# A change to a kernel

A Trainium2 kernel in raw Bass. Each change is traced through the code before it is run; then its result is given, and at the end why.

## The inputs

From the reference program:

~~~python
kernel_name = 'mk_gps_d2_gnn_r16_07cff4'
~~~

The reference program's inputs, by name, type and shape:

~~~text
x: float32 [3125, 256]
src: int32 [50000]
dst: int32 [50000]
L0_gnn_weight: float32 [256, 256]
L0_gnn_attn_l: float32 [4, 64]
L0_gnn_attn_r: float32 [4, 64]
L0_mix_w_qkv: float32 [768, 256, 5]
L0_mix_bn_gamma: float32 [768]
L0_mix_bn_beta: float32 [768]
L0_mix_w_dw: float32 [768, 1, 5]
L0_mix_w_pw: float32 [768, 32, 1]
L0_mix_w_res: float32 [256, 512, 1]
L0_mix_b_res: float32 [256]
L0_ffn_W_gat: float32 [256, 16]
L0_ffn_att_src: float32 [4, 4]
L0_ffn_att_dst: float32 [4, 4]
L0_ffn_b_gat: float32 [16]
L0_ffn_ln_gamma: float32 [16]
L0_ffn_ln_beta: float32 [16]
L0_ffn_W1: float32 [4, 256, 512]
L0_ffn_b1: float32 [4, 512]
L0_ffn_W2: float32 [4, 512, 256]
L0_ffn_b2: float32 [4, 256]
L0_ffn_edge_index: int32 [2, 65536]
L1_gnn_W_w: float32 [256, 256]
L1_gnn_W_b: float32 [256]
L1_gnn_a: float32 [256]
L1_mix_Wq: float32 [256, 256]
L1_mix_bq: float32 [256]
L1_mix_Wk: float32 [256, 256]
L1_mix_bk: float32 [256]
L1_mix_Wv: float32 [256, 256]
L1_mix_bv: float32 [256]
L1_mix_Wo: float32 [256, 256]
L1_mix_bo: float32 [256]
L1_mix_W1: float32 [256, 1024]
L1_mix_b1: float32 [1024]
L1_mix_W2: float32 [1024, 256]
L1_mix_b2: float32 [256]
L1_mix_ln1_g: float32 [256]
L1_mix_ln1_b: float32 [256]
L1_mix_ln2_g: float32 [256]
L1_mix_ln2_b: float32 [256]
L1_ffn_Wr: float32 [256, 8]
L1_ffn_W1s: float32 [256, 1024]
L1_ffn_b1s: float32 [1024]
L1_ffn_W2s: float32 [1024, 256]
L1_ffn_b2s: float32 [256]
L1_ffn_W1p: float32 [8, 256, 1024]
L1_ffn_b1p: float32 [8, 1024]
L1_ffn_W2p: float32 [8, 1024, 256]
L1_ffn_b2p: float32 [8, 256]
~~~

## The kernel

This version passes the check below. Parts that the changes do not touch are left out, as marked.

~~~python
import math
import numpy as np
import concourse.bass as bass
from concourse import mybir
from contextlib import ExitStack
FP32 = mybir.dt.float32
FP16 = mybir.dt.float16
BF16 = mybir.dt.bfloat16
I32 = mybir.dt.int32
ALU = mybir.AluOpType
ACT = mybir.ActivationFunctionType
AX = mybir.AxisListType
N = 3125
P = 125
NT = N // P
D = 256
# ... lines 17 to 19 left out
BIG = 1e30
# ... lines 21 to 35 left out
    def sem(self, name):
        self.sems.append(self.nc.alloc_semaphore(name))
        return self.sems[-1]
    def sb(self, name, shape, dt=FP32):
        return self.scope.enter_context(self.nc.sbuf_tensor(name, shape, dt))
    def dram(self, name, shape, dt=FP32):
        return self.nc.dram_tensor(name, shape, dt).ap()
class Stage:
    def __init__(self, m):
        self.m = m
    def __enter__(self):
        self.outer, self.m.scope = self.m.scope, ExitStack()
        self.sems, self.m.sems = self.m.sems, []
        return self
    def __exit__(self, *a):
        self.m.scope.close()
        self.m.scope = self.outer
        self.m.nc.clear_and_free_semaphores(self.m.sems)
        self.m.nc.all_engine_barrier()
        self.m.sems = self.sems
# ... lines 56 to 60 left out
        lo = self.used
# ... lines 62 to 69 left out
        self.sem, self.all = m.sem(name), 0
# ... lines 71 to 78 left out
    for rows in (slice(0, WHOLE), slice(WHOLE, P)):
# ... lines 80 to 102 left out
    m.XA = m.sb("X", [128, NT * D])
    m.X = m.XA[:P, :]
    m.ident = m.sb("ident", [128, 128])
    m.ps = [m.keep.enter_context(nc.psum_tensor(f"bank{i}", [128, 512], FP32)) for i in range(8)]
# ... lines 107 to 109 left out
        def _(pool):
            pool.memset(m.ident[:, :], 0.0)
            pool.drain()
            pool.affine_select(out=m.ident[:, :], in_=m.ident[:, :], compare_op=ALU.not_equal, fill=1.0,
                               base=0, pattern=[[-1, 128]], channel_multiplier=1)
            pool.drain()
LAG = 3
def turn_tiles(m, block, tag, ready, first=None, product=None):
    turned, moved = m.sem(tag + "_turned"), m.sem(tag + "_moved")
    xt = m.XT[:, :].rearrange("p (k n) -> p k n", k=K2)
    @block.tensor
    def _(pe):
        def body(t, j):
            pe.wait_ge(ready, t + 1)
            pe.wait_ge(moved, t + 1)
            for k in range(K2):
                last = pe.transpose(m.ps[j][:, k * P:(k + 1) * P], m.XN[:, bass.ds(t * D + k * 128, 128)],
                                    m.ident[:P, :P])
            last.then_inc(turned, 1)
            if product is not None and t >= LAG:
                multiply(t - LAG)
        def multiply(t):
            pe.wait_ge(moved, t + 5)
            product.multiply(pe, t)
        tiles_written_out(NT, 4, body)
        if product is not None:
            for t in range(NT - LAG, NT):
                multiply(t)
    @block.scalar
    def _(act):
        act.sem_inc(moved, 4)
        if first is not None:
            first(act)
        def body(t, j):
            act.wait_ge(turned, t + 1)
            act.copy(xt[:, :, at(t, P)],
                     m.ps[j][:, 0:K2 * P].rearrange("p (k n) -> p k n", k=K2)).then_inc(moved, 1)
        if product is None:
            tiles(act, NT, 4, body)
        else:
            product.start(act)
            for t in range(NT + LAG + 1):
                if t < NT:
                    body(t, t % 4)
                if t > LAG:
                    product.keep(act, t - LAG - 1)
# ... lines 156 to 200 left out
            def _(dve):
                tiles(dve, NT, 5, lambda t, j: dve.bn_stats(st[:, at(t, 6)], m.X[:, at(t, D)]))
                dve.drain()
                moments(dve, s3, mean[:, :], var[:, :], tmp[:, :], D).then_inc(var_ready, 1)
                if product is not None:
                    product.prepare(dve)
                dve.wait_ge(std_ready, 1)
                dve.reciprocal(rstd[:, :], var[:, :])
                dve.drain()
                tiles(dve, NT, 5, lambda t, j: dve.tensor_scalar(
                    m.XN[:, at(t, D)], m.X[:, at(t, D)], mean[:, at(t, 1)], rstd[:, at(t, 1)],
                    ALU.subtract, ALU.mult).then_inc(normed, 1))
                if product is not None:
                    product.after(dve)
            if product is not None:
                @block.sync
                def _(sp):
                    product.load(sp)
                    product.store(sp)
                @block.gpsimd
                def _(pool):
                    product.beside(pool, normed)
# ... lines 223 to 226 left out
class Gnn0Nodes:
    H, C = 4, 64
# ... lines 229 to 238 left out
        self.logits = m.sb("g0_logits", [P, NT, 2 * self.H])
# ... lines 240 to 245 left out
        m, H = self.m, self.H
        rows = m.XN[:, :].rearrange("p (t d) -> p t d", d=D)
# ... lines 248 to 255 left out
        w, att, prod, H = self.w, self.att, self.prod, self.H
# ... lines 257 to 277 left out
        bank = m.ps[4 + t % 4]
# ... lines 279 to 282 left out
class Gnn0Edges:
    H, C, PART = 4, 64, 5
    def __init__(self, m, near):
        H, C = self.H, self.C
# ... lines 287 to 295 left out
        self.rows = [m.sem(f"g0_rows{g}") for g in range(self.parts)]
# ... lines 297 to 312 left out
    def logits(self, dve, g):
        ts = self.of(g)
        e, tot = self.e[:, ts, :], self.tot[:, ts]
        dve.wait_ge(self.rows[g], 16 * 2 * self.PART)
        dve.tensor_tensor(e, self.al[:, ts, :], self.near[:, ts, D:], ALU.add)
        dve.drain()
        dve.scalar_tensor_tensor(e, e, 0.01, e, ALU.mult, ALU.max)
        dve.drain()
        dve.tensor_reduce(tot, e, AX.X, ALU.max)
        dve.drain()
        dve.tensor_tensor(e, e, self.heads_wide(g), ALU.subtract).then_inc(self.e_ready, 1)
# ... lines 324 to 328 left out
        m, H, C, ts = self.m, self.H, self.C, self.of(g)
# ... lines 330 to 354 left out
        self.var_ready, self.root, self.ratio, self.logged, self.scaled = (
            m.sem("l0_" + x) for x in ("var_ready", "root", "ratio", "logged", "scaled"))
# ... lines 357 to 445 left out
    turned, moved, made, copied, var_ready, std_ready, affine = (
        m.sem("q0_" + x) for x in ("turned", "moved", "made", "copied", "var_ready", "std_ready", "affine"))
# ... lines 448 to 451 left out
        def _(sp):
            nodes.load(sp)
            edges.load(sp)
            loads(sp, wq[:, :, :], io["w_qkv_t"].rearrange("(k p) o -> p k o", p=128))
            loads(sp, gb[:, 0, :], io["L0_mix_bn_gamma_cols"])
            loads(sp, gb[:, 1, :], io["L0_mix_bn_beta_cols"])
            nodes.store(sp)
        @block.gpsimd
        def _(pool):
            placing.send(pool, 30)
            pool.wait_ge(nodes.w_ready, 1)
            pool.wait_ge(nodes.stored.sem, nodes.stored.all)
            edges.gather(pool)
# ... lines 465 to 565 left out
def mix0_attention(m, routes, placing):
    nc, io = m.nc, m.io
    G = 4
# ... lines 569 to 597 left out
        def _(sp):
            sp.wait_ge(zeroed, 1)
            for a in range(4):
                loads(sp, pw[32 * a:32 * a + 32, :, 32 * a:32 * a + 32],
                      io["w_pw_t"].rearrange("i (j a c) -> i j a c", a=4, c=32)[:, :, a, :])
            loads(sp, dw[:, :], io["w_dw_mid_cols"])
            loads(sp, wres[:, :, :], io["w_res_t"].rearrange("(k p) d -> p k d", p=128))
            loads(sp, bres[:, :], io["L0_mix_b_res"].partition_broadcast(P))
            routes.clear(sp)
        n_loads = 16 * (4 + 3)
        @block.gpsimd
        def _(pool):
            pool.memset(pw[:, :, :], 0.0).then_inc(zeroed, 1)
            placing.send(pool, 128)
# ... lines 612 to 781 left out
        self.tag, self.read, self.cols = tag, read, cols
        self.key_room = m.sb(tag + "_key", [128, read])
        self.other_room = m.sb(tag + "_other", [128, read], I32)
        self.key, self.other = self.key_room[:, 0:cols], self.other_room[:, 0:cols]
# ... lines 786 to 789 left out
        self.m, self.ed = m, ed
# ... lines 791 to 798 left out
    def rows(self):
        return self.table.rearrange("(p c) one -> p (c one)", p=128)
# ... lines 801 to 808 left out
        lo, hi = self.known * BC, blocks * BC
# ... lines 810 to 837 left out
    last = dve.scalar_tensor_tensor(r, q, -float(cols), pos, ALU.mult, ALU.add)
# ... lines 839 to 843 left out
    m.high = m.sb("high", [128, 128])
    m.ones = m.sb("ones", [128, 512])
# ... lines 846 to 873 left out
    def __init__(self, m, ed, key_in, other_in, line_in, sb, H, placing=None):
        self.placing, self.off = placing, 0 if placing is None else placing.BLOCKS
        self.m, self.ed, self.key_in, self.other_in, self.line_in = m, ed, key_in, other_in, line_in
        cols, tag = ed.cols, ed.tag
        self.cols, self.nb = cols, cols // BC
# ... lines 879 to 883 left out
        self.H = H
# ... lines 885 to 891 left out
        self.pick = sb(tag + "_pick", [128, BC, KB])
# ... lines 893 to 905 left out
        self.hi = [halves[:, i * 1024:i * 1024 + 512].rearrange("p (t b) -> p t b", b=KB) for i in range(2)]
        self.lo = [halves[:, i * 1024 + 512:(i + 1) * 1024].rearrange("p (t b) -> p t b", b=KB) for i in range(2)]
# ... lines 908 to 977 left out
        ed, cols = self.ed, self.cols
# ... lines 979 to 1027 left out
        before = self.H3[:, at(t, BC), :]
# ... lines 1029 to 1036 left out
        done = dve.tensor_reduce(self.pos[:, at(t, BC)], self.pick[:, :, :], AX.X, ALU.add)
# ... lines 1038 to 1041 left out
        cols = self.cols
# ... lines 1043 to 1073 left out
        m, ed, cols = self.m, self.ed, self.cols
# ... lines 1075 to 1099 left out
        m, nb = self.m, self.nb
# ... lines 1101 to 1142 left out
        bank = self.m.ps[g]
# ... lines 1144 to 1207 left out
        self.m, self.ed, self.key_in, self.other_in, self.line_in = m, ed, key_in, other_in, line_in
        cols, tag = ed.read, ed.tag
        self.cols, self.nb = ed.cols, cols // BC
# ... lines 1211 to 1215 left out
        both = sb(tag + "_within", [128, 2, BC * KB], FP16)
# ... lines 1217 to 1223 left out
        self.pick = flat_far[:, 1536:1536 + 2 * BC * KB].bitcast(FP32).rearrange("p (c b) -> p c b", b=KB)
# ... lines 1225 to 1228 left out
        self.high, self.rest = ([sb(f"{tag}_{x}{i}", [128, KB], FP16) for i in range(2)] for x in ("high", "rest"))
# ... lines 1230 to 1279 left out
        t, use = self.block_of(n)
# ... lines 1281 to 1284 left out
        ed, cols = self.ed, self.ed.read
# ... lines 1286 to 1341 left out
        now, high, rest = self.now[:, :], self.high[t % 2][:, :], self.rest[t % 2][:, :]
# ... lines 1343 to 1361 left out
        nb = self.nb
# ... lines 1363 to 1403 left out
        m, nb = self.m, self.nb
# ... lines 1405 to 1438 left out
        before, kind = divmod(t * self.USES + use - 2, self.USES)
# ... lines 1440 to 1455 left out
        bank = self.bank(t, g + 1)
# ... lines 1457 to 1481 left out
        m, cols = self.m, self.cols
# ... lines 1483 to 1504 left out
        nb = self.nb
# ... lines 1506 to 1538 left out
class RowsByProducts:
    BLOCKS, GROUP = 4, 4
    def __init__(self, m, ed, G, W, first, saved, place):
        self.saved = saved
        self.m, self.ed, self.G, self.W, self.first = m, ed, G, W, first
        self.n = self.BLOCKS * BC
        self.lo = ed.cols - self.n
# ... lines 1546 to 1549 left out
        self.turned = [place(f"gp_turned{i}", [128, self.GROUP * 128]) for i in range(2)]
        self.part = [place(f"gp_part{i}", [128, NT * W]) for i in range(2)]
        self.bank = m.ps[6]
# ... lines 1553 to 1566 left out
        row = lambda n: self.m.row16[:, 0:n].rearrange("p (e two) -> p e two", two=2).unsqueeze(1).broadcast_to((128, BC, n // 2, 2))
# ... lines 1568 to 1571 left out
        b, W = c // BC, self.W
        part = self.part[c % 2]
# ... lines 1574 to 1624 left out
            def _(sp):
                placing.clear(sp)
                s.sync(sp, lambda sp: x_loaded.nodes(sp, m.X[:, :].rearrange("p (t d) -> p t d", d=D),
                                                     m.io["x"].rearrange("(t p) d -> p t d", p=P)))
                sp.wait_ge(x_loaded.sem, x_loaded.all)
            @block.gpsimd
            def _(pool):
                placing.first(pool)
                for t in range(3):
                    placing.learn(pool, s.pos, t + 1)
                    placing.send(pool, BC)
                placing.learn(pool, s.pos, placing.BLOCKS)
                placing.send(pool, 66)
            @block.vector
            def _(dve):
                s.vector(dve)
            @block.tensor
            def _(pe):
                s.tensor(pe)
            @block.scalar
            def _(act):
                s.scalar(act)
def nodes_of(table, lo=0):
# ... lines 1648 to 1650 left out
        self.H = H
# ... lines 1652 to 1654 left out
        self.lo = m.sb(tag + "_lo", [P, NT])
        self.hi = m.sb(tag + "_hi", [P, NT])
        self.has = m.sb(tag + "_has", [P, NT])
class SpreadLogits:
    def __init__(self, m, tag, ed, sp_, table, logits):
        H, cols = sp_.H, ed.cols
        self.m, self.ed, self.sp_, self.table, self.logits = m, ed, sp_, table, logits
# ... lines 1662 to 1669 left out
        self.loads, self.rows, self.back = (Loads(m, tag + x) for x in ("_bounds_loaded", "_rows_placed", "_raw_loaded"))
        self.cleared, self.goal_ready, self.idx_ready, self.own_sem = (
            m.sem(tag + x) for x in ("_cleared", "_goal_ready", "_idx_ready", "_own"))
# ... lines 1673 to 1678 left out
    def clear(self, sp):
        zeros = self.m.zero16[:, 0:512].bitcast(FP32)
        sp.dma_start(self.placed.rearrange("(p a b) h -> p a (b h)", p=128, a=self.ed.cols * self.sp_.H // 256),
                     zeros.unsqueeze(1).broadcast_to((128, self.ed.cols * self.sp_.H // 256, 256))).then_inc(self.cleared, 16)
# ... lines 1683 to 1685 left out
    def first_own(self, pool):
        pool.wait_ge(self.idx_ready, 1)
        pool.indirect_dma_start(out=self.own[:, :], out_offset=None, in_=self.table,
                                in_offset=bass.IndirectOffsetOnAxis(ap=self.first_i[:, :], axis=0)
                                ).then_inc(self.own_sem, 16)
    def place(self, pool, n, kept=None):
        for t in range(self.sent, self.sent + n):
            if kept is not None:
                pool.wait_ge(kept, t + 5)
            pool.indirect_dma_start(out=self.placed,
                                    out_offset=bass.IndirectOffsetOnAxis(ap=self.dst_i[:, t:t + 1], axis=0),
# ... lines 1697 to 1699 left out
    def goals(self, dve):
        sp_, dst, E = self.sp_, self.dst, 128 * self.ed.cols
# ... lines 1702 to 1713 left out
    def positions(self, dve):
        sp_, ed, cols, first = self.sp_, self.ed, self.ed.cols, self.first
# ... lines 1716 to 1718 left out
        dve.drain().then_inc(self.idx_ready, 1)
# ... lines 1720 to 1727 left out
    def spread(self, dve):
        sp_ = self.sp_
        dve.wait_ge(self.back.sem, 16)
# ... lines 1731 to 1735 left out
def join_nodes(m, tag, ed, sp_, H, F, GT, last, result, r_stored, add_nodes, own_e=None, early=None, late=None, then=None):
    nc, cols = m.nc, ed.cols
    HF = H * F
    W = HF + 2 * H
    NG = NT // GT
    per_bank = min(512 // (W + 1), GT)
    in_bank = lambda t: (t // per_bank % 8, t % per_bank * (W + 1))
    with Stage(m):
        early, late = early or m.sb, late or m.sb
        dg = early(tag + "_dg", [128, H + 1, 128])
        mask = early(tag + "_mask", [128, 128])
        neg = early(tag + "_neg", [128, 128])
        a = early(tag + "_a", [128, H, 128])
        wt = dg[:, 0:H, :]
        wtt = a
        row = m.sb(tag + "_row", [128, W + 1])
        node = m.sb(tag + "_node", [128, P])
        final = m.sb(tag + "_final", [128, 1])
# ... lines 1754 to 1761 stand in the diff
         logits_ready, weights) = (m.sem(tag + x) for x in (
             "_dg_ready", "_wide", "_a_ready", "_expd", "_wt_ready", "_turned", "_back", "_summed", "_row_ready", "_carried",
             "_read", "_node_ready", "_idx_ready", "_logits_ready", "_weights"))
        rows = [m.sem(f"{tag}_rows{g}") for g in range(NG)]
        with nc.Block() as block:
            @block.gpsimd
            def _(pool):
                pool.iota(node[:, :], [[1, P]], base=0, channel_multiplier=0,
                          allow_small_or_imprecise_dtypes=True).then_inc(node_ready, 1)
                pool.iota(less[:, :], [[-P, NT]], base=0, channel_multiplier=0,
                          allow_small_or_imprecise_dtypes=True).then_inc(node_ready, 1)
                pool.wait_ge(idx_ready, 1)
                if r_stored is not None:
                    pool.wait_ge(*r_stored)
                for t in range(NT):
                    pool.indirect_dma_start(out=ends[t // GT][:, t % GT, :], out_offset=None, in_=result,
                                            in_offset=bass.IndirectOffsetOnAxis(ap=end_i[:, t:t + 1], axis=0)
                                            ).then_inc(rows[t // GT], 16)
            if then is not None:
                @block.sync
                def _(sp):
                    sp.wait_ge(rows[NG - 1], 16 * GT)
# ... lines 1784 to 1797 stand in the diff
                dve.tensor_tensor(final[0:127, :], m.ps[7][0:127, 0:1], ed.key[0:127, 0:1], ALU.not_equal)
                dve.scalar_tensor_tensor(mask[:, :], m.ps[H][:, 0:128], ed.key[:, 0:1], m.high[:, :], ALU.is_equal, ALU.mult)
                dve.drain()
                dve.tensor_scalar(neg[:, :], mask[:, :], -1.0, BIG, ALU.add, ALU.mult)
                for h in range(H):
                    dve.tensor_tensor(a[:, h, :], m.ps[h][:, 0:128], mask[:, :], ALU.mult)
                dve.drain()
                for h in range(H):
                    dve.tensor_tensor(a[:, h, :], a[:, h, :], neg[:, :], ALU.add)
# ... lines 1807 to 1811 left out
                dve.drain().then_inc(a_ready, 1)
# ... lines 1813 to 1817 left out
                dve.wait_ge(expd, 1)
                for h in range(H):
                    dve.tensor_tensor(wt[:, h, :], wt[:, h, :], mask[:, :], ALU.mult)
                dve.drain().then_inc(wt_ready, 1)
                dve.wait_ge(turned, 1)
                for h in range(H):
                    dve.tensor_copy(wtt[:, h, :], m.ps[h][:, 0:128])
                dve.drain().then_inc(back, 1)
                dve.wait_ge(summed, 1)
                for h in range(H):
                    dve.tensor_copy(row[:, h * F:(h + 1) * F], m.ps[4 + h][:, 0:F])
                    dve.tensor_copy(row[:, HF + h:HF + h + 1], m.ps[4 + h][:, F:F + 1])
                dve.drain().then_inc(row_ready, 1)
# ... lines 1831 to 1837 stand in the diff
                        bank, lo = in_bank(g * GT + j)
                        rc = m.ps[bank][:P, lo:lo + n * (W + 1)].rearrange("p (t w) -> p t w", w=W + 1)
                        use = rc[:, :, W]
                        js = slice(j, j + n)
                        dve.tensor_copy(mc[:, js, :], rc[:, :, HF + H:W])
                        dve.tensor_copy(part[:, js, :], rc[:, :, HF:HF + H])
                        dve.tensor_copy(wc[:, js, :], use.unsqueeze(2).broadcast_to((P, n, H)))
                    dve.drain()
                    dve.tensor_scalar(we[:, :, :], wc[:, :, :], -1.0, BIG, ALU.add, ALU.mult)
                    dve.drain()
                    dve.tensor_tensor(mc[:, :, :], mc[:, :, :], we[:, :, :], ALU.add)
                    dve.wait_ge(rows[g], 16 * GT)
# ... lines 1850 to 1863 left out
                    dve.drain().then_inc(logits_ready, 1)
                    dve.wait_ge(weights, g + 1)
# ... lines 1866 to 1876 left out
                    def carried_row(j):
                        bank, lo = in_bank(g * GT + j)
                        return m.ps[bank][:P, lo:lo + HF]
# ... lines 1880 to 1886 left out
            def _(act):
                act.wait_ge(a_ready, 1)
                act.activation(wt[:, :, :], a[:, :, :], ACT.Exp).then_inc(expd, 1)
                for g in range(NG):
                    act.wait_ge(logits_ready, g + 1)
                    for x in (me, mc) + ((ws,) if own_e is not None else ()):
                        act.activation(x[:, :, :], x[:, :, :], ACT.Exp)
                    act.drain().then_inc(weights, 1)
            @block.tensor
            def _(pe):
                pe.matmul(m.ps[7][0:127, 0:1], m.ident[:, 1:128], ed.key[:, 0:1], start=True, stop=True)
                pe.wait_ge(dg_ready, 1)
                for h in range(H + 1):
                    x = pe.matmul(m.ps[h][:, 0:128], m.ones[:, 0:128], dg[:, h, :], start=True, stop=True)
                x.then_inc(wide, 1)
                pe.wait_ge(wt_ready, 1)
                for h in range(H):
                    x = pe.transpose(m.ps[h][:, 0:128], wt[:, h, :], m.ident[:, :])
                x.then_inc(turned, 1)
                pe.wait_ge(back, 1)
# ... lines 1907 to 1910 left out
                x.then_inc(summed, 1)
                pe.wait_ge(row_ready, 1)
                for t in range(NT):
                    bank, lo = in_bank(t)
                    if t >= 8 * per_bank:
                        pe.wait_ge(read, t - 8 * per_bank + 1)
                    pe.matmul(m.ps[bank][:P, lo:lo + W + 1], pick[:, t, :], row[:, :], start=True, stop=True
                              ).then_inc(carried, 1)
class GatNodes(NodeProduct):
    H, F = 4, 4
    AHEAD = 15
    def __init__(self, m, hg, placing, spots, ex):
        self.placing, self.spots, self.ex = placing, spots, ex
        self.back = m.sb("gn_back", [128, COLS0])
        super().__init__(m, "gn", self.H * self.F + 2 * self.H)
        HF, H = self.H * self.F, self.H
# ... lines 1927 to 1931 left out
        io, HF = self.m.io, self.H * self.F
# ... lines 1933 to 1938 left out
    def store(self, sp):
        m = self.m
        for t in range(0, NT, 5):
            ts = slice(t, t + 5)
# ... lines 1943 to 1955 left out
        w, H, HF = self.w, self.H, self.H * self.F
# ... lines 1957 to 1967 left out
    def rows(self, t):
        return self.hg[:, t, :]
def gat_edges(m, ed, ex, near, arena, next_edges, next_lists, placing):
    nc, io = m.nc, m.io
    H, F, cols = 4, 4, ed.cols
    HF, W = H * F, H * F + 2 * H
    nb = cols // BC
# ... lines 1975 to 1977 left out
    with Stage(m):
        last = m.sb("ge_last", [128, W])
        G = near[:, :].rearrange("p (t w) -> p t w", w=W)
        spread = Spread(m, "ge", ed, H)
        own_e = m.sb("ge_own_e", [P, NT, H])
        result = m.dram("ge_result", [128 * cols, W])
# ... lines 1984 to 2042 left out
                def _(pool):
                    def gather(t):
                        if t >= 2:
                            pool.wait_ge(rows[t % 2], 16 * BC * (t // 2))
                        for c in range(t * BC, (t + 1) * BC):
                            pool.indirect_dma_start(out=G[:, c, 0:HF + H], out_offset=None, in_=m.gat_src,
                                                    in_offset=bass.IndirectOffsetOnAxis(ap=ed.other[:, c:c + 1], axis=0)
                                                    ).then_inc(rows[t % 2], 16)
                    s.place(pool, NT - s.sent)
                    gather(0)
                    s.first_own(pool)
                    for t in range(1, nb - by.BLOCKS):
                        gather(t)
# ... lines 2056 to 2151 left out
                def _(pe):
                    n = 0
                    for i in range(2):
                        ex.tensor_up(pe, 0, i)
                    for q in range(ex.CHUNKS):
                        for j in range(ex.CT):
                            if j < ex.tiles_of(q):
                                ex.tensor_down(pe, q, j)
                                s1.tensor_slot(pe, n)
                                by.tensor_slot(pe, n)
                                n += 1
                            if q + 1 < ex.CHUNKS:
                                ex.tensor_up(pe, q + 1, j)
                                s1.tensor_slot(pe, n)
                                by.tensor_slot(pe, n)
                                n += 1
                    for n in range(n, s1.slots):
                        s1.tensor_slot(pe, n)
                    pe.wait_ge(ex.kept, ex.E * NT)
                    s1.tensor_end(pe)
# ... lines 2172 to 2244 left out
    done = dve.drain()
    if ready is not None:
        done.then_inc(ready, 1)
class Gates0:
    H, E, C = 4, 4, 16
# ... lines 2250 to 2266 left out
        m, H, E, C = self.m, self.H, self.E, self.C
# ... lines 2268 to 2296 left out
        wide = tmp[:, :].unsqueeze(2).broadcast_to((P, NT, E))
# ... lines 2298 to 2313 left out
    def __init__(self, m, tag, F, ring, place=None):
# ... lines 2315 to 2329 left out
class Experts0:
    E, FC, CT = 4, 4, 2
    PER = -(-NT // CT)
# ... lines 2333 to 2340 left out
        self.rows = arena.all[:P, 0:NT * (D + 4)]
# ... lines 2342 to 2344 left out
        self.back = m.sem("x0_back")
# ... lines 2346 to 2425 left out
        self.rows = m.sb(self.tag + "_rows", [128, self.tiles], I32)
# ... lines 2427 to 2429 left out
class Ffn1:
    E, FC, S = 8, FF // 128, TS // 128
    FIRST, GROUP, HERE, B, SCALED = 5, 5, 15, 3, 2
    def __init__(self, m, r):
        self.m, self.r = m, r
        E, FC, S = self.E, self.FC, self.S
# ... lines 2436 to 2443 left out
        self.count, self.before, self.pos, self.pick = (m.sb("x1_" + x, [128, NT, E]) for x in ("count", "before", "pos", "pick"))
        self.need, self.num, self.rest, self.end = (m.sb("x1_" + x, [128, E]) for x in ("need", "num", "rest", "end"))
# ... lines 2446 to 2497 left out
            def _(sp):
                self.sync(sp)
            @block.gpsimd
            def _(pool):
                self.gpsimd(pool)
            @block.vector
            def _(dve):
                self.vector(dve)
            @block.scalar
            def _(act):
                self.scalar(act)
            @block.tensor
            def _(pe):
                self.tensor(pe)
# ... lines 2512 to 2884 left out
class NodesBetween:
    H, F = 2, 128
    GROUPS = ((0, 6), (6, 12), (12, 18), (18, 23), (23, 25))
# ... lines 2888 to 2986 left out
    def vector(self, dve):
# ... lines 2988 to 3008 left out
        def norm(g):
            ts = slice(*self.GROUPS[g])
# ... lines 3011 to 3029 left out
        dve.wait_ge(self.ex.back, 32 * self.ex.E)
# ... lines 3031 to 3044 left out
    def scalar(self, act):
# ... lines 3046 to 3054 left out
        act.wait_ge(self.ex.back, 32 * self.ex.E)
        act.wait_ge(self.gates.ready, 1)
        gate(self.FIRST)
        for g, (lo, hi) in enumerate(self.GROUPS):
# ... lines 3059 to 3063 left out
            for t in range(lo, hi):
                act.activation(m.XN[:, t * D:(t + 1) * D], self.x(t), ACT.Identity, bias=self.less[:, t:t + 1],
                               scale=self.rstd[:, t:t + 1]).then_inc(self.normed, 1)
            for t in range(lo, hi):
                act.wait_ge(self.turned, t + 1)
                act.copy(xt[:, :, t * P:(t + 1) * P], self.turned_bank(t).rearrange("p (k n) -> p k n", k=K2)
                         ).then_inc(self.moved, 1)
    def tensor(self, pe):
        m = self.m
        for lo, hi in self.GROUPS:
            for t in range(lo, hi):
# ... lines 3075 to 3079 left out
                last.then_inc(self.turned, 1)
# ... lines 3081 to 3089 left out
def between_layers(m, ex, ed):
    with Stage(m):
        x = NodesBetween(m, ex, ed)
        with m.nc.Block() as block:
            @block.sync
            def _(sp):
                x.sync(sp)
            @block.gpsimd
            def _(pool):
                x.gpsimd(pool)
            @block.vector
            def _(dve):
                x.vector(dve)
            @block.scalar
            def _(act):
                x.scalar(act)
# ... lines 3106 to 3111 stand in the diff
    with Stage(m):
        spread = Spread(m, "he", ed, H)
# ... lines 3114 to 3141 stand in the diff
    def __init__(self, m, hT):
        self.m = m
        self.wq, self.wo = (m.sb("m1_w" + x, [128, K2, D]) for x in "qo")
        self.w1 = m.sb("m1_w1", [128, K2, FF])
        self.w2 = m.sb("m1_w2", [128, FF // 128, D])
        self.bq, self.nbq, self.g1, self.s1 = (m.sb("m1_" + x, [128, K2]) for x in ("bq", "nbq", "g1", "s1"))
        self.b1 = m.sb("m1_b1", [128, FF // 128])
# ... lines 3149 to 3154 left out
        small = Arena(hT, self.WORDS)
# ... lines 3156 to 3180 left out
    def mask(self, pool):
# ... lines 3182 to 3215 left out
    def keys_scalar(self, act):
        for t in range(NT):
            act.wait_ge(self.klow, t + 1)
            act.activation(self.k_low[t % 2][:, :], self.k_low[t % 2][:, :], ACT.Exp).then_inc(self.kexp, 1)
# ... lines 3220 to 3258 left out
def sums_and_mix1(m, ed, spread, result, last):
    nc = m.nc
    H, F, cols = 2, 128, ed.cols
    HF, W = D, D + 2 * H
    FC = FF // 128
    CT = 2
# ... lines 3265 to 3268 left out
    LAST = NT // CT
    assert nb == NT
    own_blocks = lambda c: range(max(2 * c - 1, 0), 2 * c + 1) if c < LAST - 1 else (nb - 3 - (LAST - c),)
    with Stage(m):
# ... lines 3273 to 3279 left out
        top, den = (m.sb("he_" + k, [128, H]) for k in ("top", "den_in"))
# ... lines 3281 to 3296 left out
        with nc.Block() as block:
# ... lines 3298 to 3329 left out
            def _(sp):
                x.load_keys(sp)
                edges.bounds(sp)
                edges.reload(sp)
                x.load(sp)
                for t in range(nb):
                    sp.wait_ge(summed, t + 1)
                    sp.dma_start(result.rearrange("(p t) w -> p t w", p=128)[:, slice(*span(t)), :],
                                 buf[t % R][:, 0:span(t)[1] - t * BC, :]).then_inc(stored[t % R], 16)
                for j in range(R):
                    sp.wait_ge(stored[j], 16 * len(range(j, nb, R)))
# ... lines 3341 to 3422 left out
            def _(act):
# ... lines 3424 to 3433 left out
                def queries(c):
# ... lines 3435 to 3443 left out
                    act.activation(ql[:, :, 0:w], ql[:, :, 0:w], ACT.Exp, scale=-1.0).then_inc(S["q_phi"], 1)
# ... lines 3445 to 3450 left out
                def move(c):
                    w = width(c)
                    act.wait_ge(S["y_turned"], c + 1)
                    for k in range(K2):
                        act.activation(yT(c)[:, k, :], two(m.ps[3], w)[:, k, :], ACT.Identity, bias=x.s1[:, k:k + 1],
                                       scale=x.g1[:, k:k + 1])
                    act.drain().then_inc(S["y_moved"], 1)
# ... lines 3458 to 3471 left out
                for c in range(LAST + 1):
# ... lines 3473 to 3477 left out
                        hidden(c - 1)
                    for t in own_blocks(c)[1:]:
                        weigh(t)
                    root(c, 0, rs[2])
                    if c >= 2:
                        root(c - 2, 1, rs[c % 2])
# ... lines 3484 to 3491 stand in the diff
            @block.vector
            def _(dve):
                def logits(t):
                    j = t % R
                    lo, hi = span(t)
                    v, g = buf[j][:, 0:hi - lo, :], e[j][:, 0:hi - lo, :]
                    mx = v[:, :, HF + H:]
                    dve.wait_ge(rows[j], 16 * (BC * (t // R) + hi - lo))
                    dve.tensor_tensor(g, v[:, :, HF:HF + H], spread.ke[:, lo:hi, :], ALU.add)
# ... lines 3501 to 3506 left out
                    for h in range(H):
                        back = mx[:, ::-1, h]
# ... lines 3509 to 3516 left out
                def sums(t):
# ... lines 3518 to 3538 left out
                    dve.drain().then_inc(summed, 1)
# ... lines 3540 to 3595 left out
                dve.memset(top[:, :], -BIG)
                x.keys_vector(dve, edges.goals_and_positions)
                edges.spread(dve)
                dve.drain()
                for c in range(LAST + 1):
                    reciprocals(c)
                    logits(own_blocks(c)[0])
                    attention(c)
# ... lines 3604 to 3615 stand in the diff
                    if c >= 2:
                        second_norm(c - 2)
                logits(nb - 1)
                second_norm(LAST - 1)
                sums(nb - 1)
                second_variance(LAST)
                second_norm(LAST)
# ... lines 3623 to 3665 left out
def pack_experts(W1, b1, W2, b2):
    E, _, F = W1.shape
# ... lines 3668 to 3692 left out
def kernel(**inputs):
# ... lines 3694 to 3697 left out
    io = {k: nc.dram_tensor("in_" + k, a.shape, mybir.dt.from_np(a.dtype), kind="ExternalInput").ap()
          for k, a in arrays.items()}
    io["out"] = nc.dram_tensor("out", (N, D), FP32, kind="ExternalOutput").ap()
# ... lines 3701 to 3703 left out
~~~

## The check

Each version is built for the chip and then run in the instruction-level simulator with its race detector on. The run must end, and the outputs must be finite and agree with the reference within bounds. A version can fail by a data race, a semaphore race, a deadlock, NaN or inf, wrong values, a read of memory that it has not written, or a refusal by the build. The simulator fills memory that was never written with NaN and refuses most reads of bytes that still belong to an earlier tile.

## Change 1, to the kernel above

~~~diff
--- before.py
+++ after.py
@@ -1754,8 +1754,8 @@
         less = m.sb(tag + "_less", [128, NT])
         pick = late(tag + "_pick", [128, NT, P])
         end = m.sb(tag + "_end", [P, NT])
-        end_i = m.sb(tag + "_end_i", [P, NT], I32)
-        ends = [late(f"{tag}_re{g}", [P, GT, W]) for g in range(NG)]
+        end_i = m.sb(tag + "_end_i", [128, NT], I32)
+        ends = [late(f"{tag}_re{g}", [128, GT, W]) for g in range(NG)]
         me, mc, mx, we, wc, ws, den, part = (m.sb(tag + x, [P, GT, H]) for x in (
             "_me", "_mc", "_mx", "_we", "_wc", "_ws", "_den", "_part"))
         (dg_ready, wide, a_ready, expd, wt_ready, turned, back, summed, row_ready, carried, read, node_ready, idx_ready,
@@ -1784,14 +1784,16 @@
                     then(sp)
             @block.vector
             def _(dve):
+                dve.memset(end_i[:, :], 0)
+                dve.memset(final[:, :], 1.0)
                 dve.tensor_scalar(end[:, :], sp_.hi[:, :], -1.0, 0.0, ALU.add, ALU.max)
+                dve.drain()
+                dve.tensor_copy(end_i[:P, :], end[:, :])
+                dve.drain().then_inc(idx_ready, 1)
                 dve.tensor_scalar(dg[:, H, :], m.ident[:, :], ed.key[:, cols - 1:cols], None, ALU.mult)
                 for h in range(H):
                     dve.tensor_scalar(dg[:, h, :], m.ident[:, :], last[:, HF + H + h:HF + H + h + 1], None, ALU.mult)
                 dve.drain().then_inc(dg_ready, 1)
-                dve.tensor_copy(end_i[:, :], end[:, :])
-                dve.memset(final[:, :], 1.0)
-                dve.drain().then_inc(idx_ready, 1)
                 dve.wait_ge(node_ready, 2)
                 dve.tensor_scalar(less[:, :], less[:, :], ed.key[:, 0:1], None, ALU.add)
                 dve.wait_ge(wide, 1)
@@ -1831,7 +1833,7 @@
                 for g in range(NG):
                     ts = slice(g * GT, (g + 1) * GT)
                     has = sp_.has[:, ts].unsqueeze(2).broadcast_to((P, GT, H))
-                    re = ends[g]
+                    re = ends[g][:P, :, :]
                     dve.wait_ge(carried, (g + 1) * GT)
                     for j in range(0, GT, per_bank):
                         n = min(per_bank, GT - j)
@@ -3106,6 +3108,203 @@
             @block.tensor
             def _(pe):
                 x.tensor(pe)
+def join_rows(m, tag, ed, sp_, last, result):
+    nc, cols, H, F = m.nc, ed.cols, sp_.H, 128
+    HF, S = H * F, 2 * H + 1
+    W = HF + 2 * H
+    PARTS = ((0, 10), (10, 20), (20, 25))
+    BANKS, PER = 7, 512 // HF
+    with Stage(m):
+        dg = m.sb(tag + "_dg", [128, H + 1, 128])
+        mask, neg = (m.sb(tag + x, [128, 128]) for x in ("_mask", "_neg"))
+        a = m.sb(tag + "_a", [128, H, 128])
+        wt, wtt = dg[:, 0:H, :], a
+        row = m.sb(tag + "_row", [128, W + 1])
+        node = m.sb(tag + "_node", [128, P])
+        final = m.sb(tag + "_final", [128, 1])
+        less = m.sb(tag + "_less", [128, NT])
+        pick = m.sb(tag + "_pick", [128, NT, P])
+        end = m.sb(tag + "_end", [P, NT])
+        end_i = m.sb(tag + "_end_i", [128, NT], I32)
+        ends = m.sb(tag + "_ends", [128, NT, W])
+        re = ends[:P, :, :]
+        me, mc, mx, we, wc, den, part, nothing = (m.sb(tag + x, [P, NT, H]) for x in (
+            "_me", "_mc", "_mx", "_we", "_wc", "_den", "_part", "_nothing"))
+        none = m.sb(tag + "_none", [P, NT])
+        (dg_ready, wide, a_ready, expd, wt_ready, turned, back, summed, row_ready, small, carried, read, node_ready, idx_ready,
+         logits_ready, weights, scaled, weighed) = (m.sem(tag + x) for x in (
+             "_dg_ready", "_wide", "_a_ready", "_expd", "_wt_ready", "_turned", "_back", "_summed", "_row_ready", "_small",
+             "_carried", "_read", "_node_ready", "_idx_ready", "_logits_ready", "_weights", "_scaled", "_weighed"))
+        rows = [m.sem(f"{tag}_rows{g}") for g in range(len(PARTS))]
+        part_of = lambda t: next(g for g, (lo, hi) in enumerate(PARTS) if lo <= t < hi)
+        smalls = m.ps[7][:P, 0:NT * S].rearrange("p (t s) -> p t s", s=S)
+        carried_row = lambda t: m.ps[t // PER % BANKS][:P, t % PER * HF:(t % PER + 1) * HF]
+        with nc.Block() as block:
+            @block.gpsimd
+            def _(pool):
+                pool.iota(node[:, :], [[1, P]], base=0, channel_multiplier=0,
+                          allow_small_or_imprecise_dtypes=True).then_inc(node_ready, 1)
+                pool.iota(less[:, :], [[-P, NT]], base=0, channel_multiplier=0,
+                          allow_small_or_imprecise_dtypes=True).then_inc(node_ready, 1)
+                pool.wait_ge(idx_ready, 1)
+                for t in range(NT):
+                    pool.indirect_dma_start(out=ends[:, t, :], out_offset=None, in_=result,
+                                            in_offset=bass.IndirectOffsetOnAxis(ap=end_i[:, t:t + 1], axis=0)
+                                            ).then_inc(rows[part_of(t)], 16)
+            @block.vector
+            def _(dve):
+                dve.memset(end_i[:, :], 0)
+                dve.memset(final[:, :], 1.0)
+                dve.tensor_scalar(end[:, :], sp_.hi[:, :], -1.0, 0.0, ALU.add, ALU.max)
+                dve.drain()
+                dve.tensor_copy(end_i[:P, :], end[:, :])
+                dve.drain().then_inc(idx_ready, 1)
+                dve.tensor_scalar(dg[:, H, :], m.ident[:, :], ed.key[:, cols - 1:cols], None, ALU.mult)
+                for h in range(H):
+                    dve.tensor_scalar(dg[:, h, :], m.ident[:, :], last[:, HF + H + h:HF + H + h + 1], None, ALU.mult)
+                dve.drain().then_inc(dg_ready, 1)
+                dve.memset(row[:, W:W + 1], 1.0)
+                dve.wait_ge(node_ready, 2)
+                dve.tensor_scalar(less[:, :], less[:, :], ed.key[:, 0:1], None, ALU.add)
+                dve.wait_ge(wide, 1)
+                dve.tensor_tensor(final[0:127, :], m.ps[7][0:127, 0:1], ed.key[0:127, 0:1], ALU.not_equal)
+                dve.scalar_tensor_tensor(mask[:, :], m.ps[H][:, 0:128], ed.key[:, 0:1], m.high[:, :], ALU.is_equal, ALU.mult)
+                dve.drain()
+                dve.tensor_scalar(neg[:, :], mask[:, :], -1.0, BIG, ALU.add, ALU.mult)
+                for h in range(H):
+                    dve.tensor_tensor(a[:, h, :], m.ps[h][:, 0:128], mask[:, :], ALU.mult)
+                dve.drain()
+                for h in range(H):
+                    dve.tensor_tensor(a[:, h, :], a[:, h, :], neg[:, :], ALU.add)
+                dve.drain()
+                dve.tensor_reduce(row[:, HF + H:W], a[:, :, :], AX.X, ALU.max)
+                dve.drain()
+                for h in range(H):
+                    dve.tensor_scalar(a[:, h, :], a[:, h, :], row[:, HF + H + h:HF + H + h + 1], None, ALU.subtract)
+                dve.drain().then_inc(a_ready, 1)
+                def picks(lo, hi):
+                    for t in range(lo, hi):
+                        dve.tensor_scalar(pick[:, t, :], node[:, :], less[:, t:t + 1], final[:, :], ALU.is_equal, ALU.mult)
+                picks(0, 5)
+                dve.wait_ge(expd, 1)
+                for h in range(H):
+                    dve.tensor_tensor(wt[:, h, :], wt[:, h, :], mask[:, :], ALU.mult)
+                dve.drain().then_inc(wt_ready, 1)
+                picks(5, 11)
+                dve.wait_ge(turned, 1)
+                for h in range(H):
+                    dve.tensor_copy(wtt[:, h, :], m.ps[h][:, 0:128])
+                dve.drain().then_inc(back, 1)
+                picks(11, NT)
+                dve.wait_ge(summed, 1)
+                for h in range(H):
+                    dve.tensor_copy(row[:, h * F:(h + 1) * F], m.ps[4 + h][:, 0:F])
+                    dve.tensor_copy(row[:, HF + h:HF + h + 1], m.ps[4 + h][:, F:F + 1])
+                dve.drain().then_inc(row_ready, 1)
+                has = sp_.has[:, :].unsqueeze(2).broadcast_to((P, NT, H))
+                dve.tensor_scalar(none[:, :], sp_.has[:, :], -1.0, 1.0, ALU.mult, ALU.add)
+                dve.tensor_scalar(nothing[:, :, :], has, -1.0, BIG, ALU.add, ALU.mult)
+                dve.wait_ge(small, 1)
+                dve.tensor_copy(mc[:, :, :], smalls[:, :, H:2 * H])
+                dve.tensor_copy(part[:, :, :], smalls[:, :, 0:H])
+                dve.tensor_copy(wc[:, :, :], smalls[:, :, 2 * H].unsqueeze(2).broadcast_to((P, NT, H)))
+                dve.drain()
+                dve.tensor_scalar(we[:, :, :], wc[:, :, :], -1.0, BIG, ALU.add, ALU.mult)
+                dve.drain()
+                dve.tensor_tensor(mc[:, :, :], mc[:, :, :], we[:, :, :], ALU.add)
+                dve.drain()
+                def logits(g):
+                    ts = slice(*PARTS[g])
+                    n = ts.stop - ts.start
+                    dve.wait_ge(rows[g], 16 * n)
+                    dve.tensor_tensor(me[:, ts, :], re[:, ts, HF + H:W], has[:, ts, :], ALU.mult)
+                    dve.drain()
+                    dve.tensor_tensor(me[:, ts, :], me[:, ts, :], nothing[:, ts, :], ALU.add)
+                    dve.drain()
+                    dve.tensor_tensor(mx[:, ts, :], me[:, ts, :], mc[:, ts, :], ALU.max)
+                    dve.drain()
+                    dve.tensor_tensor(me[:, ts, :], me[:, ts, :], mx[:, ts, :], ALU.subtract)
+                    dve.tensor_tensor(mc[:, ts, :], mc[:, ts, :], mx[:, ts, :], ALU.subtract)
+                    dve.drain().then_inc(logits_ready, 1)
+                def shares(g):
+                    ts = slice(*PARTS[g])
+                    dve.wait_ge(weights, g + 1)
+                    dve.tensor_tensor(we[:, ts, :], me[:, ts, :], has[:, ts, :], ALU.mult)
+                    dve.tensor_tensor(wc[:, ts, :], wc[:, ts, :], mc[:, ts, :], ALU.mult)
+                    dve.drain()
+                    dve.tensor_tensor(den[:, ts, :], re[:, ts, HF:HF + H], we[:, ts, :], ALU.mult)
+                    dve.tensor_tensor(part[:, ts, :], part[:, ts, :], wc[:, ts, :], ALU.mult)
+                    dve.drain()
+                    dve.tensor_tensor(den[:, ts, :], den[:, ts, :], part[:, ts, :], ALU.add)
+                    dve.drain()
+                    dve.tensor_tensor(den[:, ts, :], den[:, ts, :],
+                                      none[:, ts].unsqueeze(2).broadcast_to((P, ts.stop - ts.start, H)), ALU.add)
+                    dve.drain()
+                    dve.reciprocal(den[:, ts, :], den[:, ts, :])
+                    dve.drain()
+                    dve.tensor_tensor(we[:, ts, :], we[:, ts, :], den[:, ts, :], ALU.mult)
+                    dve.drain().then_inc(scaled, 1)
+                    dve.tensor_tensor(wc[:, ts, :], wc[:, ts, :], den[:, ts, :], ALU.mult)
+                    dve.drain()
+                def add_carried(g):
+                    for t in range(*PARTS[g]):
+                        dve.wait_ge(carried, t + 1)
+                        for h in range(H):
+                            x = m.X[:, t * D + h * F:t * D + (h + 1) * F]
+                            done = dve.scalar_tensor_tensor(x, carried_row(t)[:, h * F:(h + 1) * F], wc[:, t, h:h + 1], x,
+                                                            ALU.mult, ALU.add)
+                        done.then_inc(read, 1)
+                def add_ends(lo, hi):
+                    x = m.X[:, lo * D:hi * D].rearrange("p (t d) -> p t d", d=D)
+                    dve.wait_ge(weighed, hi)
+                    dve.tensor_tensor(x, x, re[:, lo:hi, 0:HF], ALU.add)
+                for g, (lo, hi) in enumerate(PARTS):
+                    logits(g)
+                    shares(g)
+                    add_carried(g)
+                    dve.drain()
+                    for t in range(lo, hi, 5):
+                        add_ends(t, t + 5)
+            @block.scalar
+            def _(act):
+                act.wait_ge(a_ready, 1)
+                act.activation(wt[:, :, :], a[:, :, :], ACT.Exp).then_inc(expd, 1)
+                for g, (lo, hi) in enumerate(PARTS):
+                    act.wait_ge(logits_ready, g + 1)
+                    for x in (me, mc):
+                        act.activation(x[:, lo:hi, :], x[:, lo:hi, :], ACT.Exp)
+                    act.drain().then_inc(weights, 1)
+                    act.wait_ge(scaled, g + 1)
+                    for t in range(lo, hi):
+                        for h in range(H):
+                            f = re[:, t, h * F:(h + 1) * F]
+                            done = act.activation(f, f, ACT.Copy, scale=we[:, t, h:h + 1])
+                        done.then_inc(weighed, 1)
+            @block.tensor
+            def _(pe):
+                pe.matmul(m.ps[7][0:127, 0:1], m.ident[:, 1:128], ed.key[:, 0:1], start=True, stop=True)
+                pe.wait_ge(dg_ready, 1)
+                for h in range(H + 1):
+                    x = pe.matmul(m.ps[h][:, 0:128], m.ones[:, 0:128], dg[:, h, :], start=True, stop=True)
+                x.then_inc(wide, 1)
+                pe.wait_ge(wt_ready, 1)
+                for h in range(H):
+                    x = pe.transpose(m.ps[h][:, 0:128], wt[:, h, :], m.ident[:, :])
+                x.then_inc(turned, 1)
+                pe.wait_ge(back, 1)
+                for h in range(H):
+                    pe.matmul(m.ps[4 + h][:, 0:F], wtt[:, h, :], last[:, h * F:(h + 1) * F], start=True, stop=True)
+                    x = pe.matmul(m.ps[4 + h][:, F:F + 1], wtt[:, h, :], last[:, HF + h:HF + h + 1],
+                                  start=True, stop=True)
+                x.then_inc(summed, 1)
+                pe.wait_ge(row_ready, 1)
+                for t in range(NT):
+                    x = pe.matmul(m.ps[7][:P, t * S:(t + 1) * S], pick[:, t, :], row[:, HF:], start=True, stop=True)
+                x.then_inc(small, 1)
+                for t in range(NT):
+                    if t >= BANKS * PER:
+                        pe.wait_ge(read, t - BANKS * PER + 1)
+                    pe.matmul(carried_row(t), pick[:, t, :], row[:, 0:HF], start=True, stop=True).then_inc(carried, 1)
 def gnn1_edges_mix1(m, ed):
     H, F, cols = 2, 128, ed.cols
     W = D + 2 * H
@@ -3114,28 +3313,7 @@
         result = m.dram("he_result", [128 * cols, W])
         last = m.sb("he_last", [128, W])
         sums_and_mix1(m, ed, spread, result, last)
-        none = m.sb("he_none", [P, NT])
-        def add_nodes(dve, ts, re, rc, we, wc, den, read):
-            dve.tensor_scalar(none[:, ts], spread.has[:, ts], -1.0, 1.0, ALU.mult, ALU.add)
-            dve.drain()
-            dve.tensor_tensor(den, den, none[:, ts].unsqueeze(2).broadcast_to((P, ts.stop - ts.start, H)), ALU.add)
-            dve.drain()
-            dve.reciprocal(den, den)
-            dve.drain()
-            dve.tensor_tensor(we, we, den, ALU.mult)
-            dve.tensor_tensor(wc, wc, den, ALU.mult)
-            dve.drain()
-            for rows, w in ((re, we), (rc, wc)):
-                for j in range(ts.stop - ts.start):
-                    for h in range(H):
-                        lo = (ts.start + j) * D + h * F
-                        x = m.X[:, lo:lo + F]
-                        done = dve.scalar_tensor_tensor(x, rows(j)[:, h * F:(h + 1) * F], w[:, j, h:h + 1], x,
-                                                        ALU.mult, ALU.add)
-                    if rows is rc:
-                        done.then_inc(read, 1)
-                dve.drain()
-        join_nodes(m, "hj", ed, spread, H, F, 5, last, result, None, add_nodes)
+        join_rows(m, "hj", ed, spread, last, result)
 class Mix1:
     HD = 32
     WORDS = 3980
@@ -3484,8 +3662,8 @@
                     if c < LAST:
                         queries(c + 1)
                 weigh(nb - 2)
+                move(LAST)
                 root(LAST - 1, 1, rs[(LAST - 1) % 2])
-                move(LAST)
                 hidden(LAST)
                 weigh(nb - 1)
                 root(LAST, 1, rs[LAST % 2])
@@ -3604,12 +3782,13 @@
                     for t in own_blocks(c)[1:]:
                         logits(t)
                     sums(own_blocks(c)[0])
+                    if c == LAST:
+                        logits(nb - 2)
                     first_variance(c)
                     for t in own_blocks(c)[1:]:
                         sums(t)
                     first_norm(c)
                     if c == LAST:
-                        logits(nb - 2)
                         sums(nb - 2)
                     if c:
                         second_variance(c - 1)
~~~

### Trace

1. The hunks in order.
- `join_nodes`: `end_i` and `ends[g]` grow from `P` = 125 to 128 partitions.
- `join_nodes` vector: a new `memset(end_i, 0)`; the `final` memset and the copy into `end_i[:P, :]` move ahead of the `dg` work; `idx_ready` rises before `dg_ready`.
- `re = ends[g][:P, :, :]`.
- New `join_rows`, H = 2, F = 128, HF = 256, W = 260, S = 5, PER = 2, BANKS = 7: its own tiles and semaphores, `smalls` in bank 7, carried rows in banks 0 to 6.
- `gnn1_edges_mix1` drops `none` and `add_nodes` and calls `join_rows`.
- `sums_and_mix1` scalar: `move(LAST)` goes before `root(LAST - 1, 1, ...)`.
- `sums_and_mix1` vector: `logits(nb - 2)` goes before `first_variance(LAST)`.

2. The wider `end_i`. Are partitions 125 to 127 written before the gather? The memset covers all 128, a drain separates it from `tensor_copy(end_i[:P, :], end[:, :])`, and `dve.drain().then_inc(idx_ready, 1)` follows; the pool waits `idx_ready >= 1`. Index 0 is a row of `result`, and a repeated source row is allowed. Output and index both span 128 partitions. Other uses of `ends` in the omitted lines of `join_nodes` cannot be checked. The `final` memset is drained before `final[0:127, :]` is written.

3. Space in `join_rows`, bytes per partition: `pick` 25·125·4 = 12500, `ends` 25·260·4 = 26000, `dg` 1536, `a` 1024, `mask` and `neg` 1024, `row` 1044, `node` 500, eight [25, 2] tiles 1600. The old call held five `ends` of 5·260·4 = 5200, also 26000, and the same `pick`; eight [5, 2] tiles took 320. Growth is about 1.3 KiB, while `none` moves inward.

4. First writes under the new names. `row[:, W:W + 1]` by memset, `row[:, 258:260]` by the reduce, `row[:, 0:256]` and `row[:, 256:258]` by the copies, all before the drain that raises `row_ready`. `picks(0, 5)`, `picks(5, 11)`, `picks(11, NT)` cover 25 tiles ahead of that same drain. `less` is written after `node_ready >= 2`, with drains before `picks`. `none` and `nothing` are written before the drain after the three `smalls` copies. `result` was waited for by `sp.wait_ge(stored[j], ...)` in the earlier stage, which ends in `all_engine_barrier`.

5. Bank 7. The first matmul writes `m.ps[7][0:127, 0:1]`; the vector read waits `wide`, raised by a later matmul, and the Trainium skill, "PSUM — Partial Sum Buffer", states that matmuls start and complete in program order. The `smalls` matmuls write columns 0:5 for t = 0, 60:65 for t = 12, 120:125 for t = 24, after `row_ready`. Each has `start=True, stop=True`, which clears bits and leaves data. `row[:, HF:]` is columns 256:261: denominators, maxima, the one, matching `smalls[:, :, 0:H]`, `[H:2 * H]`, `[2 * H]`. The reads wait `small >= 1`, and `t // PER % BANKS` never reaches 7, so nothing writes that bank afterwards.

6. Banks 0 to 5 early. `mask` reads bank 2, `a` reads banks 0 and 1; the transposes into banks 0 and 1 wait `wt_ready`, raised behind drains. The `wtt` copies wait `turned`, the sums into banks 4 and 5 wait `back`, their copies wait `summed`. `wt` aliases `dg`, last read by matmuls before `wide`; the Exp waits `a_ready`. The chain ends at `row_ready`, before any carried row.

7. The carried ring, run by hand.
- t = 0: bank 0, columns 0:256. t = 1: bank 0, 256:512. t = 13: bank 6, 256:512. None of these waits on `read`.
- t = 14: bank 0, 0:256, waits `read >= 1`. t = 15: bank 0, 256:512, waits `read >= 2`.
- t = 16: bank 1, 0:256, waits `read >= 3`. t = 24: bank 5, 0:256, waits `read >= 11`.
The bytes are ordered: `read >= t - 13` means tile t − 14, the previous owner of those columns, has been read.

8. Is the bank ordered as well? `add_carried(0)` reads tile 0, does `done.then_inc(read, 1)`, then passes `dve.wait_ge(carried, 2)`, long satisfied, and reads `carried_row(1)`, bank 0, columns 256:512, partitions 0 to 124. The same increment releases `pe.wait_ge(read, 1)`, and the matmul for t = 14 writes bank 0, columns 0:256, partitions 0 to 124. No line makes that matmul wait for `read >= 2`, and no line makes the read of tile 1 wait for `carried >= 15`. The Trainium skill, "PSUM — Partial Sum Buffer", says that two engines on one bank and quadrant collide even at disjoint columns, and that guards go by bank. Both streams start from the same increment, so they overlap. The pair repeats: t = 16 against tile 3, through t = 24 against tile 11. The other direction occurs too: the read of tile 14 waits `carried >= 15` only.

9. Does the passing `in_bank` show that such sharing is harmless? For the old "hj" call, W + 1 = 261, `per_bank` = min(512 // 261, 5) = 1: one tile per bank, and its `read` wait guarded whole banks. For H = F = 4, W + 1 = 25; `GT` is not printed, and that call reads only after `carried >= (g + 1) * GT`. Reuse of half a bank against a running reader is new in this change, so the finding of step 8 stands.

10. Deadlock in `join_rows`. Tile t of the tensor stream needs `read >= t - 13`, and the vector stream needs `carried >= t + 1` before raising `read` to t + 1: tile 14 needs 1, tile 24 needs 11, both reachable. Part 0: `rows[0] >= 160`, `logits_ready` 1, `weights` 1, `scaled` 1, `weighed` 5 then 10. Part 2: `rows[2] >= 80`, `weighed >= 25`. Each `rows[g]` is awaited at its full count. No cycle forms.

11. Scalar against vector. The in-place scaling of `re[:, t, 0:256]` waits `scaled`; the vector reads of `re` before that touch columns 256:260, and `add_ends` waits `weighed >= hi`. `we[:, ts, :]` of a later part is a different slice from the one being read as `scale`. The Exp on `mc[:, lo:hi, :]` sits between `logits_ready` and `weights`. A drain separates `add_carried` from `add_ends` on `m.X`. `scalar_tensor_tensor` takes one PSUM input. The scalar-engine page lists per-partition pointer scales for an activation.

12. The two reorderings. `move(LAST)` waits `S["y_turned"] >= LAST + 1`; whether that depends on `root(LAST - 1, 1, ...)` is in omitted lines. `logits(nb - 2)` still precedes `sums(nb - 2)`, and `weigh(nb - 2)` follows `root(LAST, 0, rs[2])` on the scalar queue as before; the remaining waits of `first_variance` and `weigh` are left out.

13. Weighing. The printed lines show no unwritten read, no illegal operand and no cycle. They do show a TensorE write and a VectorE read of the same bank and quadrants with no order between them, on every schedule: the matmul for t = 14 into bank 0 against the read of `carried_row(1)`. The columns are disjoint, so a detector working by bytes alone would let it through, which leaves some chance of a pass. The forecast is a PSUM bank conflict reported as a data race in `join_rows`.

Verdict before the run: it fails with a data race (chance of passing: 30 in 100).

### Result

The version failed with a data race.

~~~text
PsumBankConflict: PSUM bank conflict (core 0): DVE READ(bank0) and the earlier PE WRITE(bank0) both use PSUM bank 0, partitions 0-31, and nothing orders them: the earlier instruction is PE instruction #9373 and engine DVE is only synchronized with PE instructions through #9372.
Prior Instruction I-24315 :  PE Matmult out=[dt.float32@bank0_set+256:[[512, 125], [1, 256]]] in=[dt.float32@hj_row_set:[[261, 128], [1, 256]], dt.float32@hj_pick_set+125:[[3125, 128], [1, 125]]] start_tensor_calc=True stop_tensor_calc=True tile_size=(128, 128) tile_position=(0, 0)  update:S[hj_carried]++1
Current Instruction I-24063 : DVE TensorScalarPtr wait:S[hj_carried]>=1 out=[dt.float32@X_set:[[6400, 125], [1, 128]]] in=[dt.float32@bank0_set:[[512, 125], [1, 128]], dt.float32@hj_wc_set:[[50, 125], [1, 1]], dt.float32@X_set:[[6400, 125], [1, 128]]] op0=AluOpType.mult reverse0=False op1=AluOpType.add reverse1=False apply_transpose=False is_tensor_scalar_addr=False is_scalar_tensor_tensor=True is_tensor_tensor_scan=False negate_second_output=False 
~~~

## Trying a fix

Step 8 found the fault, bank halves guarded by column: `hj_carried`>=1 lets DVE read tile 0, `bank0`, while PE #9373 writes tile 1 at `bank0`+256. Both waits must cover a bank's two tiles, since mending one leaves the other direction open.

~~~diff
--- before.py
+++ after.py
@@ -3249,5 +3249,5 @@
                 def add_carried(g):
                     for t in range(*PARTS[g]):
-                        dve.wait_ge(carried, t + 1)
+                        dve.wait_ge(carried, min(NT, (t // PER + 1) * PER))
                         for h in range(H):
                             x = m.X[:, t * D + h * F:t * D + (h + 1) * F]
@@ -3304,5 +3304,5 @@
                 for t in range(NT):
                     if t >= BANKS * PER:
-                        pe.wait_ge(read, t - BANKS * PER + 1)
+                        pe.wait_ge(read, (t // PER - BANKS + 1) * PER)
                     pe.matmul(carried_row(t), pick[:, t, :], row[:, 0:HF], start=True, stop=True).then_inc(carried, 1)
 def gnn1_edges_mix1(m, ed):
~~~

Tiles 0 and 1 are now read at `carried` >= 2, and tiles 14 and 15 are written at `read` >= 2, so each bank changes hands whole. Tile 24 waits `read` >= 12 and is read at `carried` >= 25, its final count, so no cycle arises. No space is added. The remaining risk is a later fault, such as wrong values, hidden by this stop; the early bank uses in `join_rows` are ordered up to `row_ready`. Chance of passing: 88 in 100.

The patched version passed the check.

The run confirms that the patched version passes (not run on a chip); it does not test either hunk alone. The patch cures the fault with no more order than the bank rule asks. It gives up the overlap of reading one half of a bank while the other half is written, and keeps the packing. "Step 8 found the fault" holds for the kind only: step 8 names t = 14 against tile 1, not the reported pair.

## Why change 1 failed

The rule that decides comes from the Trainium skill, "PSUM — Partial Sum Buffer": two engines on one bank and quadrant need an order, whatever the addresses. Before the change, `per_bank` = 1 gave each tile of the "hj" call its own bank, so waits counted by tile were also waits by bank.

On a chip a collision raises an error and spoils reads. The reported pair would likely seldom overlap, since `logits(0)` and `shares(0)` precede the read; the t = 14 pair starts from one increment and likely would (not run).

The trace in hindsight. The forecast of a PSUM bank conflict in `join_rows` was right; the first pair was not. Step 8 decided it by guarding per bank, and its counts recount correctly. It named t = 14 against the read of tile 1, a real fault that the second hunk removes, but passed over tile 0's read against tile 1's matmul, although its remark on tile 14 has that form. Step 13 is incomplete in the same way. Its doubt about a detector working by bytes alone is settled: the checker works by bank. Steps 2 and 12 left questions to left-out lines; the patched version keeps those edits and passes.

To carry over. When a change packs several matmul outputs into one PSUM bank, check the waits per bank and quadrant from the first trip: each read by another engine must be ordered against every write there, either after it or before it. Here the reader waits for both writes of its trip, and a reusing matmul waits for both reads of the trip before. A semaphore passed "long ago" orders only the instructions its count covers.
